# A change to a kernel

A Trainium2 kernel in raw Bass. Each change is traced through the code before it is run; then its result is given, and at the end why.

## The inputs

The reference program's inputs, by name, type and shape:

~~~text
x: float32 [3327, 128]
adj: float32 [3327, 3327]
L0_gnn_W: float32 [128, 128]
L0_gnn_b: float32 [128]
L1_gnn_cmt_weight: float32 [4096, 1]
L1_gnn_W: float32 [128, 128]
L1_gnn_a1: float32 [128, 1]
L1_gnn_a2: float32 [128, 1]
L2_gnn_node_weight: float32 [256, 128]
L2_gnn_node_bias: float32 [128]
L2_gnn_edge_weight: float32 [128, 128]
L2_gnn_edge_bias: float32 [128]
L3_gnn_gat_W: float32 [3, 128, 128]
L3_gnn_gat_a: float32 [3, 256, 1]
L3_gnn_edge_Wih: float32 [384, 128]
L3_gnn_edge_Whh: float32 [384, 128]
L3_gnn_edge_bih: float32 [384]
L3_gnn_edge_bhh: float32 [384]
L3_gnn_node_Wih: float32 [384, 128]
L3_gnn_node_Whh: float32 [384, 128]
L3_gnn_node_bih: float32 [384]
L3_gnn_node_bhh: float32 [384]
~~~

## The kernel

This version passes the check below. Parts that the changes do not touch are left out, as marked.

~~~python
from contextlib import ExitStack
import concourse.bass as bass
from concourse import mybir
from concourse.alu_op_type import AluOpType as ALU
ACT = mybir.ActivationFunctionType
AX = mybir.AxisListType
F32, BF16, F16, I8, I32 = (mybir.dt.float32, mybir.dt.bfloat16, mybir.dt.float16, mybir.dt.int8, mybir.dt.int32)
N, F = 3327, 128
P = 128
TILES = -(-N // P)
NP = TILES * P
GROUPS = TILES // 2
PAIRS = GROUPS // 2
GW = 2 * P
CHUNKS = GROUPS
CW = 2 * GW
HEADS = 3
ALPHA = 0.2
EPS = 1e-5
NO_EDGE = -127.0
CODE = 2.0 ** 46
PAD_SCORE = -1e38
MAX_WIDTH = 512
BLOCKS = [(o, min(MAX_WIDTH, NP - o)) for o in range(0, NP, MAX_WIDTH)]
G3 = 3 * F
VR = 6 * HEADS
def program(nc, d, out):
    ctx = ExitStack()
    with ctx:
        def sb(name, shape, dt=F32):
            return ctx.enter_context(nc.sbuf_tensor(name, shape, dt))
        def sem(name):
            return ctx.enter_context(nc.semaphore(name))
# ... lines 34 to 40 left out
        V = shared[0:VR, :]
        ring = sb("ring", [P, CHUNKS, CW])
        Pb = sb("Pb", [P, 2, 2, NP])
# ... lines 44 to 83 left out
        cols = sb("cols", [P, 16, TILES])
        rs, sd, D, dg, mn, nf1, zs, std, rstd, ndg, npos, fin, mean, var, diff, nneg = (cols[:, k, :] for k in range(16))
        m2 = sb("m2", [P, 2, 2])
        um = sb("um", [P, 2, 2])
        nm = sb("nm", [P, 2, 2])
        rz = sb("rz", [P, 2, 2])
        row = sb("row", [1, 4])
        flag = sb("flag", [1, 4], I32)
        ps = ctx.enter_context(nc.psum_tensor("ps", [P, 8, MAX_WIDTH], F32))
        def UA(par):
            return ps[:, par, 0:GW]
        def UP(par):
            return ps[:, 2 + par, 0:GW]
        def UN(par):
            return ps[:, 4 + par, 0:GW]
        def Z(par):
            return ps[:, 6 + par, 0:GW].rearrange("p (a f) -> p a f", a=2)
        def TB(k):
            return ps[:, 2 + k, :]
        def GT(par):
            return ps[:, 4 + 2 * par:6 + 2 * par, :]
        xT_kept = nc.dram_tensor("xT_kept", [P, NP], F32, kind="Internal").ap()
        ncodes = nc.dram_tensor("ncodes", [GROUPS, P, 2, NP], I8, kind="Internal").ap()
        codes = nc.dram_tensor("codes", [GROUPS, P, 2, NP], I8, kind="Internal").ap()
# ... lines 108 to 127 left out
        staged = sem("staged")
        hstaged = sem("hstaged")
        mask_done = sem("mask_done")
        u_done = sem("u_done")
        u_out = sem("u_out")
        z_done = sem("z_done")
        z_out = sem("z_out")
        y_done = sem("y_done")
        st_done = sem("st_done")
        mv_done = sem("mv_done")
        x_done = sem("x_done")
        turned = sem("turned")
        xT_done = sem("xT_done")
        cols_done = sem("cols_done")
        e_done = sem("e_done")
        e_out = sem("e_out")
        wk_in = sem("wk_in")
        s_done = sem("s_done")
        shifted = sem("shifted")
        leaky = sem("leaky")
        e_leaky = sem("e_leaky")
        p_done = sem("p_done")
        t_done = sem("t_done")
        q_done = sem("q_done")
        es_zero = sem("es_zero")
        mm_done = sem("mm_done")
        rz_done = sem("rz_done")
        pre_done = sem("pre_done")
        th_done = sem("th_done")
        gv = sem("gv")
        cand_done = sem("cand_done")
        n_done = sem("n_done")
        gru_done = sem("gru_done")
        un_out = sem("un_out")
        ncode_in = sem("ncode_in")
        ncoded = sem("ncoded")
        ncode_out = sem("ncode_out")
        spilled = sem("spilled")
        em_done = sem("em_done")
        em_out = sem("em_out")
        em_leaky = sem("em_leaky")
        nblock_in = [sem(f"nblock_in{b}") for b in range(4)]
        nstep = sem("nstep")
        xT_back = sem("xT_back")
        sync_passed = sem("sync_passed")
        vector_passed = sem("vector_passed")
        out_done = sem("out_done")
        block = ctx.enter_context(nc.Block())
        class Places:
            def __init__(self, order, buffers):
                self.order, self.buffers, self.lag = order, buffers, len(buffers) - 1
                assert len(order) == 2 * CHUNKS
            def at(self, par, c):
                return self.order[par * CHUNKS + c]
            def sbuf(self, par, c):
                return self.buffers[self.at(par, c)]
            def psum(self, par, c):
                return TB(self.at(par, c))
            def earlier(self, base, g, par, c):
                k = par * CHUNKS + c
                back = next(n for n in range(1, 2 * CHUNKS) if self.order[k - n] == self.order[k])
                if is_(g, 0) and back > c:
                    return base * CHUNKS
                return (base + g) * CHUNKS + c + 1 - back
        flat = lambda a: a[:].rearrange("p a n -> p (a n)")
        four_places = Places([0, 1, 2, 3] * 3 + [0, 1, 2] + [0, 1, 2, 3] * 2 + [0, 1, 2],
                             [qt[:, 0], qt[:, 1], flat(stage), flat(hstage)])
        two_places = Places([0, 1] * CHUNKS, [qt[:, 0], qt[:, 1]])
        nblock = hstage[:].rearrange("p a n -> p (a n)").bitcast(I8).rearrange("p (q w) -> p q w", q=4)
        class Cells:
            def __init__(self, space):
                cells = space[:, 4 * F:16 * F].rearrange("p (k a f) -> p k a f", k=6, a=2)
                self.pre = space[:, 0:4 * F].rearrange("p (a f) -> p a f", a=2)
                self.hn, self.inn, self.rh, self.cand, self.n, self.hm = (cells[:, k] for k in range(6))
        one_space = Cells(work)
        two_spaces = [Cells(ring[:, 4 * par:4 * par + 4].rearrange("p c w -> p (c w)")) for par in range(2)]
        USES = ((GROUPS + 1) // 2, GROUPS // 2)
        CONSTS = 4 + 4 * HEADS
        W_ALL = 16 * 19
        NB = len(BLOCKS)
        NSTEPS = 1 + 2 * NB
        def groups(eng, body):
            body(0, 0, 0)
            body(1, 1, 0)
            with eng.Fori(0, (GROUPS - 3) // 2) as i:
                body(i * 2 + 2, 0, i + 1)
                body(i * 2 + 3, 1, i + 1)
            body(GROUPS - 1, 0, GROUPS // 2)
        def is_(g, k):
            return isinstance(g, int) and g == k
        def either(eng, section):
            eng.wait_ge(flag_ready, 1)
            negative = eng.value_load(flag[0:1, 0:1], min_val=0, max_val=1)
            with eng.If(negative):
                section(True)
            with eng.Else():
                section(False)
        def passed(eng, s):
            eng.sem_inc(s, 1)
        def ge(eng, s, value):
            if not isinstance(value, int) or value > 0:
                eng.wait_ge(s, value)
        @block.sync
        def _(sp):
# ... lines 232 to 236 left out
            for e in range(2):
                k += [(gb[:, e, 0:3].rearrange("p a f -> p (a f)"), d["gbi"][e:e + 1].to_broadcast([P, G3])),
                      (stage[:, e], d["gbh"][e:e + 1, 0:2 * F].to_broadcast([P, 2 * F])),
                      (gb[:, e, 3], d["gbh"][e:e + 1, 2 * F:].to_broadcast([P, F]))]
            assert 16 * len(k) == W_ALL
            for dst, src in k:
                sp.dma_start(dst, src).then_inc(weights_in, 16)
            def nat_load(g, par):
                sp.dma_start(Pb[:, par], d["adj"][g]).then_inc(nat_in[par], 16)
            def nat(g, par, n):
                if not is_(g, 0) and not is_(g, GROUPS - 1):
                    sp.wait_ge(diag_done, g)
                    passed(sp, sync_passed)
                    sp.wait_ge(summed, g * 2)
                    passed(sp, sync_passed)
                    nat_load(g + 1, 1 - par)
                sp.wait_ge(coded, g + 1)
                passed(sp, sync_passed)
                sp.dma_start(codes[g], code[:, par]).then_inc(code_out[par], 16)
# ... lines 256 to 258 left out
            def ring_group(pas, g, free, before):
                for c in range(CHUNKS):
                    sp.wait_ge(free, before + c + 1)
                    if c == 0 or pas == 3:
                        passed(sp, sync_passed)
                    sp.dma_start(ring[:, c], d["adjT"][g, :, c]).then_inc(ring_in[c], 16)
            def ring_pass(pas):
                with sp.Fori(0, GROUPS) as g:
                    ring_group(pas, g, ring_free, (g + pas * GROUPS) * CHUNKS)
            def code_load(unit, g, par):
                ge(sp, s_done, (unit * GROUPS + g) * 2 if is_(g, 0) else (unit * GROUPS + g - 1) * 2)
                passed(sp, sync_passed)
                sp.dma_start(code[:, par], codes[g]).then_inc(code_in[par], 16)
# ... lines 272 to 288 left out
            def heads(negative):
                if negative:
                    sp.sem_inc(ncode_out, 16)
                    with sp.Fori(0, GROUPS) as g:
                        sp.wait_ge(ncoded, g * 2 + 2)
                        passed(sp, sync_passed)
                        sp.dma_start(Pb[:, 0], d["adj"][bass.ds(g, 1)].rearrange("o p a n -> (o p) a n")).then_inc(ncode_in, 16)
                        sp.wait_ge(ncoded, g * 2 + 4)
                        passed(sp, sync_passed)
# ... lines 298 to 301 left out
                with sp.Fori(0, HEADS) as k:
                    def head_group(g, par, n):
# ... lines 304 to 307 left out
                        if negative:
                            for tt in range(2):
                                for b, (o_, w) in enumerate(BLOCKS):
# ... lines 311 to 313 left out
                                    elif is_(g, 0) and tt == 0:
                                        sp.wait_ge(s_done, (k + 1) * TILES)
                                    else:
                                        sp.wait_ge(nstep, (t - 1) * NSTEPS + 2 * (b + NB - 4) + 3)
# ... lines 318 to 323 left out
                if negative:
                    sp.wait_ge(s_done, (HEADS + 1) * TILES)
                    sp.dma_start(xT[:], xT_kept).then_inc(spilled, 16)
                    sp.wait_ge(spilled, 32)
# ... lines 328 to 335 left out
        def _(pool):
            g_ = nc.gpsimd
            g_.memset(ones[:], 1.0).then_inc(consts, 1)
            pool.wait_ge(consts, 1)
            g_.affine_select(out=ident[:], in_=ones[:], compare_op=ALU.is_equal, fill=0.0, base=0,
                             pattern=[[-1, P]], channel_multiplier=1).then_inc(consts, 1)
            for k in range(2 * HEADS):
                g_.affine_select(out=sel[:, k], in_=ones[0:VR], compare_op=ALU.is_ge, fill=0.0, base=-3 * k,
                                 pattern=[[0, P]], channel_multiplier=1).then_inc(consts, 1)
            pool.wait_ge(consts, 2 + 2 * HEADS)
            for k in range(2 * HEADS):
                g_.affine_select(out=sel[:, k], in_=sel[:, k], compare_op=ALU.is_ge, fill=0.0, base=3 * k + 2,
                                 pattern=[[0, P]], channel_multiplier=-1).then_inc(consts, 1)
            g_.tensor_copy(identb[:], ident[:]).then_inc(consts, 1)
            g_.tensor_scalar(nident[:], ident[:], NO_EDGE, 0.0, ALU.mult, ALU.add).then_inc(consts, 1)
            pool.wait_ge(xs_done, TILES)
            def stage_x(g, par, n):
                if not is_(g, 0):
                    ge(pool, u_done, g - 1)
                g_.tensor_copy(stage[:, par].rearrange("p (a f) -> p a f", a=2),
                               xs[:, bass.ds(g * 2, 2)]).then_inc(staged, 1)
# ... lines 357 to 359 left out
            def stage_l3(g, par, n):
                if not is_(g, 0):
                    pool.wait_ge(z_done, 2 + 3 * GROUPS + g - 1)
                g_.tensor_copy(hstage[:, par], xT[:, bass.ds(g * GW, GW)])
                g_.tensor_tensor(stage[:, par].rearrange("p (a f) -> p a f", a=2), x[:, bass.ds(g * 2, 2)],
                                 ndg[:, bass.ds(g * 2, 2), None].to_broadcast([P, 2, F]), ALU.mult)
                g_.tensor_tensor(gstage[:, par], gs[:, bass.ds(g * 2, 2), 0:VR],
                                 npos[:, bass.ds(g * 2, 2), None].to_broadcast([P, 2, VR]), ALU.mult)
                op = g_.tensor_tensor(nstage[:, par], gs[:, bass.ds(g * 2, 2), VR // 2:],
                                      nneg[:, bass.ds(g * 2, 2), None].to_broadcast([P, 2, VR]), ALU.mult)
                op.then_inc(staged, 1)
# ... lines 371 to 380 left out
            def stage_gru(g, par, n):
                if not is_(g, 0):
                    pool.wait_ge(u_done, 7 * GROUPS + g - 1)
                g_.tensor_copy(stage[:, par].rearrange("p (a f) -> p a f", a=2),
                               es[:, bass.ds(g * 2, 2)]).then_inc(staged, 1)
                if not is_(g, 0):
                    pool.wait_ge(z_done, 2 + 7 * GROUPS + g - 1)
                g_.tensor_copy(hstage[:, par], xT[:, bass.ds(g * GW, GW)]).then_inc(hstaged, 1)
            groups(pool, stage_gru)
        @block.scalar
        def _(act):
            A_ = nc.scalar.activation
            def copy_u(seq, g, par, scale=1.0):
                act.wait_ge(u_done, seq * GROUPS + g + 1)
                act.wait_ge(z_done, seq * GROUPS + g + (2 if is_(g, 0) else 1))
                return A_(ub[:, par], UA(par), ACT.Copy, scale=scale)
            def roots(layer):
                act.wait_ge(mv_done, layer + 1)
                A_(std[:, :], var[:, :], ACT.Sqrt, bias=epsc[:], scale=1 / F).then_inc(root, 1)
            def turn_copies(first):
                for b, (o_, w) in enumerate(BLOCKS):
                    act.wait_ge(turned, first + b + 1)
                    A_(xT[:, o_:o_ + w], ps[:, b % 4, 0:w], ACT.Copy).then_inc(xT_done, 1)
            def score_copies(before):
                for b, (o_, w) in enumerate(BLOCKS):
                    act.wait_ge(e_done, before + b + 1)
                    A_(ebc[:, o_:o_ + w], ps[:, 4 + b % 2, 0:w], ACT.Copy, scale=1 / CODE).then_inc(e_out, 1)
            def sums(g, par, n):
                act.wait_ge(nat_in[par], (n + 1) * 16)
                for tt in range(2):
                    ge(act, summed, g * 2 + tt)
                    A_(ps[:].rearrange("p a b -> p (a b)")[:, 0:NP], Pb[:, par, tt], ACT.Copy,
                       accum_out=rs[:, bass.ds(g * 2 + tt, 1)]).then_inc(summed, 1)
            groups(act, sums)
            act.wait_ge(summed, TILES)
            act.wait_ge(consts, 1)
            A_(sd[:, :], rs[:, :], ACT.Sqrt, bias=ones[:, 0:1]).then_inc(root, 1)
            groups(act, lambda g, par, n: copy_u(0, g, par).then_inc(u_out, 1))
            roots(0)
            turn_copies(0)
            score_copies(0)
            act.wait_ge(small, F1_READY)
            def probs(g, par, n):
                for tt in range(2):
                    t = g * 2 + tt
                    act.wait_ge(s_done, t + 1)
                    f = nf1[:, bass.ds(t, 1)]
                    A_(um[:, par, tt:tt + 1], m2[:, par, tt:tt + 1], ACT.Identity, bias=f)
                    A_(Pb[:, par, tt], Pb[:, par, tt], ACT.Identity, bias=f).then_inc(shifted, 1)
                    act.wait_ge(leaky, t + 1)
                    A_(Pb[:, par, tt], Pb[:, par, tt], ACT.Exp, bias=nm[:, par, tt:tt + 1], scale=-1.0,
                       accum_out=zs[:, bass.ds(t, 1)]).then_inc(p_done, 1)
                if not is_(g, 0):
                    copy_u(1, g - 1, 1 - par).then_inc(u_out, 1)
            groups(act, probs)
            copy_u(1, GROUPS - 1, 0).then_inc(u_out, 1)
            roots(1)
            def copies2(g, par, n):
                copy_u(2, g, par)
                A_(upb[:, par], UP(par), ACT.Copy).then_inc(u_out, 1)
            groups(act, copies2)
            roots(2)
            turn_copies(NB)
            def gru_tanh(e, g, w):
                act.wait_ge(pre_done, e * GROUPS + g + 1)
                A_(w.pre, w.pre, ACT.Tanh, scale=0.5).then_inc(th_done, 1)
            def gru_cand(e, g, w):
                act.wait_ge(cand_done, e * GROUPS + g + 1)
                A_(w.n, w.cand, ACT.Tanh).then_inc(n_done, 1)
            def copies3(g, par, n):
                if not is_(g, 0):
                    gru_tanh(0, g - 1, one_space)
                    gru_cand(0, g - 1, one_space)
                copy_u(3, g, par)
                A_(V[:, bass.ds(g * GW, GW)], UP(par)[0:VR], ACT.Copy).then_inc(u_out, 1)
            groups(act, copies3)
            gru_tanh(0, GROUPS - 1, one_space)
            gru_cand(0, GROUPS - 1, one_space)
            with act.Fori(0, HEADS) as k:
                act.wait_ge(s_done, (k + 1) * TILES)
                score_copies((k + 1) * NB)
                def head_probs(g, par, n):
                    for tt in range(2):
                        act.wait_ge(s_done, (k + 1) * TILES + g * 2 + tt + 1)
                        A_(Pb[:, par, tt], Pb[:, par, tt], ACT.Exp, bias=m2[:, par, tt:tt + 1], scale=-1.0,
                           accum_out=zs[:, bass.ds(g * 2 + tt, 1)]).then_inc(p_done, 1)
                    if not is_(g, 0):
                        copy_u(k + 4, g - 1, 1 - par).then_inc(u_out, 1)
                groups(act, head_probs)
                copy_u(k + 4, GROUPS - 1, 0).then_inc(u_out, 1)
            def copies4(g, par, n):
                copy_u(7, g, par, scale=1.0 / HEADS).then_inc(u_out, 1)
                if not (is_(g, 0) or is_(g, 1)):
                    gru_cand(1, g - 2, two_spaces[par])
                if not is_(g, 0):
                    gru_tanh(1, g - 1, two_spaces[1 - par])
            groups(act, copies4)
            gru_cand(1, GROUPS - 2, two_spaces[1])
            gru_tanh(1, GROUPS - 1, two_spaces[0])
# ... lines 480 to 482 left out
        def _(pe):
# ... lines 484 to 493 left out
            def product(seq, g, par, mats):
                pe.wait_ge(u_out, seq * GROUPS + g + 1)
                pe.wait_ge(z_out, seq * GROUPS + g + (2 if is_(g, 0) else 1))
                for tt in range(2):
                    for k, (u, w) in enumerate(mats(par)):
                        last = mm(Z(par)[:, tt], lhsT=u[:, tt * P:(tt + 1) * P], rhs=w, start=(k == 0),
                                  stop=(k == len(mats(par)) - 1))
                last.then_inc(z_done, 1)
            def u_finished(count):
                pe.wait_ge(ring_free, (count + 1) * CHUNKS)
                pe.sem_inc(u_done, 1)
            def turn(first, before):
                for b, (o_, w) in enumerate(BLOCKS):
                    pe.wait_ge(x_done, first + (o_ + w) // P)
                    if b >= 4:
                        pe.wait_ge(xT_done, before + b - 3)
                    for q in range(w // P):
                        last = nc.tensor.transpose(ps[:, b % 4, q * P:(q + 1) * P], x[:, o_ // P + q], ident[:])
                    last.then_inc(turned, 1)
            def scores(weight, src, before, ready=None):
                for b, (o_, w) in enumerate(BLOCKS):
                    if ready is not None:
                        pe.wait_ge(xT_done, ready + b + 1)
                    ge(pe, e_out, before + b - 1)
                    mm(ps[:, 4 + b % 2, 0:w], lhsT=weight, rhs=src[:, o_:o_ + w], start=True,
                       stop=True).then_inc(e_done, 1)
            pe.wait_ge(xs_done, TILES)
            def dense0(g, par, n):
                for c in range(CHUNKS):
                    if c == CHUNKS - 1:
                        pe.wait_ge(staged, g + 1)
                        for tt in range(2):
                            mm(UA(par)[:, tt * P:(tt + 1) * P], lhsT=stage[:, par, tt * P:(tt + 1) * P], rhs=ident[:],
                               start=False, stop=False)
                    pe.wait_ge(ring_in[c], (g + 1) * 16)
                    for jj in range(2):
                        last = mm(UA(par), lhsT=xs[:, 2 * c + jj], rhs=ring[:, c, jj * GW:(jj + 1) * GW],
                                  start=(c == 0 and jj == 0), stop=(c == CHUNKS - 1 and jj == 1))
                    last.then_inc(ring_free, 1)
                    if c == 1 and not is_(g, 0):
                        product(0, g - 1, 1 - par, lambda q: [(ub[:, q], W0[:])])
                u_finished(g + 1)
            groups(pe, dense0)
            product(0, GROUPS - 1, 0, lambda q: [(ub[:, q], W0[:])])
            def attention(seq, unit, w, places):
                base = unit * GROUPS
                def turn_chunk(g, par, c):
                    k = (base + g) * CHUNKS + c
                    if c == 0:
                        pe.wait_ge(p_done, (base + g) * 2 + 2)
                    ge(pe, q_done, places.earlier(base, g, par, c))
                    for jj in range(2):
                        for tt in range(2):
                            last = nc.tensor.transpose(places.psum(par, c)[:, (2 * jj + tt) * P:(2 * jj + tt + 1) * P],
                                                       Pb[:, par, tt, (2 * c + jj) * P:(2 * c + jj + 1) * P], ident[:])
                    last.then_inc(t_done, 1)
                def use_chunk(g, par, c):
                    pe.wait_ge(q_done, (base + g) * CHUNKS + c + 1)
                    for jj in range(2):
                        last = mm(UA(par), lhsT=x[:, 2 * c + jj], rhs=places.sbuf(par, c)[:, jj * GW:(jj + 1) * GW],
                                  start=(c == 0 and jj == 0), stop=(c == CHUNKS - 1 and jj == 1))
                    last.then_inc(mm_done, 1)
                    if c == CHUNKS - 1:
                        pe.wait_ge(mm_done, (base + g + 1) * CHUNKS)
                        pe.sem_inc(u_done, 1)
                def body(g, par, n):
                    for c in range(CHUNKS):
                        turn_chunk(g, par, c)
                        if c >= places.lag:
                            use_chunk(g, par, c - places.lag)
                        elif not is_(g, 0):
                            use_chunk(g - 1, 1 - par, CHUNKS - places.lag + c)
                        if c == 5 and not is_(g, 0):
                            product(seq, g - 1, 1 - par, lambda q: [(ub[:, q], w)])
                groups(pe, body)
                for c in range(CHUNKS - places.lag, CHUNKS):
                    use_chunk(GROUPS - 1, 0, c)
                product(seq, GROUPS - 1, 0, lambda q: [(ub[:, q], w)])
            turn(0, 0)
            pe.wait_ge(small, WREP_READY)
            scores(wrep[:], xT, 0, ready=0)
            for t in range(TILES):
                last = mm(ps[:, 6, t:t + 1], lhsT=xT[:, t * P:(t + 1) * P], rhs=w12[:, 0:1], start=True, stop=True)
            last.then_inc(cols_done, 1)
            attention(1, 0, W1[:], four_places)
            pe.wait_ge(x_done, 2 * TILES)
            pe.wait_ge(small, X16_READY)
            def layer2(negative):
                sums = lambda q: ([(ub[:, q], W2[:, 0]), (upb[:, q], W2[:, 1])] +
                                  ([(unb[:, q], W2[:, 2])] if negative else []))
                def product2(g, par):
                    if negative:
                        pe.wait_ge(un_out, g + 1)
                    product(2, g, par, sums)
                def dense2(g, par, n):
                    for c in range(CHUNKS):
                        pe.wait_ge(ring_in[c], (g + 1 + GROUPS) * 16)
                        pe.wait_ge(mask_done, g * CHUNKS + c + 1)
                        for jj in range(2):
                            cut = slice(jj * GW, (jj + 1) * GW)
                            first, final = (c == 0 and jj == 0), (c == CHUNKS - 1 and jj == 1)
                            for to, m in ((UP(par), mask), (UN(par), nmask))[:1 + negative]:
                                for k in range(2):
                                    mm(to, lhsT=x16[:, 2 * c + jj, k], rhs=m[:, (c + par) % 2, cut],
                                       start=first and k == 0, stop=final and k == 1)
                            last = mm(UA(par), lhsT=x[:, 2 * c + jj], rhs=ring[:, c, cut], start=first, stop=final)
                        last.then_inc(ring_free, 1)
                        if c == 1 and not is_(g, 0):
                            product2(g - 1, 1 - par)
                    u_finished(GROUPS + g + 1)
# ... lines 604 to 614 left out
            def gate_products(seq, e, g, par):
                pe.wait_ge(u_out, seq * GROUPS + g + 1)
                pe.wait_ge(z_out, seq * GROUPS + g + (2 if is_(g, 0) else 1))
                for tt in range(2):
                    cut = slice(tt * P, (tt + 1) * P)
                    gt = GT(par)[:, tt]
                    mm(gt[:, G3:4 * F], lhsT=hstage[:, par, cut], rhs=gru[:, 2 * e + 1, 2 * F:], start=True, stop=True)
                    mm(gt[:, 2 * F:G3], lhsT=ub[:, par, cut], rhs=gru[:, 2 * e, 2 * F:], start=True, stop=True)
                    mm(gt[:, 0:2 * F], lhsT=ub[:, par, cut], rhs=gru[:, 2 * e, 0:2 * F], start=True, stop=False)
                    last = mm(gt[:, 0:2 * F], lhsT=hstage[:, par, cut], rhs=gru[:, 2 * e + 1, 0:2 * F], start=False,
                              stop=True)
                last.then_inc(z_done, 1)
            def layer3(negative):
                masked = ((mask, 0, gstage), (nmask, VR // 2, nstage))[:1 + negative]
                def dense3(g, par, n):
                    for c in range(CHUNKS):
# ... lines 631 to 639 left out
                        for jj in range(2):
                            cut = slice(jj * GW, (jj + 1) * GW)
                            first, final = (c == 0 and jj == 0), (c == CHUNKS - 1 and jj == 1)
                            for m, at, _ in masked:
                                mm(UP(par)[0:VR], lhsT=gs[:, 2 * c + jj, at:at + VR], rhs=m[:, (c + par) % 2, cut],
                                   start=first and at == 0, stop=final and m is masked[-1][0])
                            last = mm(UA(par), lhsT=x[:, 2 * c + jj], rhs=ring[:, c, cut], start=first, stop=final)
                        last.then_inc(ring_free, 1)
# ... lines 648 to 654 left out
            def heads(negative):
                with pe.Fori(0, HEADS) as k:
                    pe.wait_ge(wk_in, k + 1)
                    scores(selk[:, 0], V, (k + 1) * NB)
                    if negative:
                        pe.wait_ge(e_out, (k + 2) * NB)
                        for b, (o_, w) in enumerate(BLOCKS):
                            if b >= 2:
                                pe.wait_ge(em_out, k * NB + b - 1)
                            mm(ps[:, 4 + b % 2, 0:w], lhsT=selk[:, 1], rhs=V[:, o_:o_ + w], start=True,
                               stop=True).then_inc(em_done, 1)
                    attention(k + 4, k + 1, wk[:], two_places if negative else four_places)
            either(pe, heads)
            def node(g, par, n):
                pe.wait_ge(staged, 2 * GROUPS + g + 1)
                for tt in range(2):
                    cut = slice(tt * P, (tt + 1) * P)
                    last = nc.tensor.transpose(UA(par)[:, cut], stage[:, par, cut], ident[:])
                last.then_inc(u_done, 1)
                if not is_(g, 0):
                    pe.wait_ge(hstaged, g)
                    gate_products(7, 1, g - 1, 1 - par)
# ... lines 677 to 681 left out
        def _(ve):
            v = nc.vector
            steps = [0]
            def step(ins):
                ins.then_inc(small, 1)
                steps[0] += 1
                ve.wait_ge(small, steps[0])
# ... lines 689 to 700 left out
            def scan(g, par, n):
                ve.wait_ge(nat_in[par], (n + 1) * 16)
                ge(ve, diag_done, g)
                v.tensor_reduce(mn[:, bass.ds(g * 2, 2)], Pb[:, par], AX.X, ALU.min)
                ge(ve, code_out[par], n * 16)
                v.tensor_scalar(code[:, par], Pb[:, par], 0.0, NO_EDGE, ALU.is_le, ALU.mult).then_inc(coded, 1)
                for tt in range(2):
                    op = v.tensor_tensor(hb[:, tt], Pb[:, par, tt, bass.ds(g * GW + tt * P, P)], ident[:], ALU.mult)
                op.then_inc(diag_prod, 1)
                ve.wait_ge(coded, g + 1)
# ... lines 711 to 732 left out
            def tile(a, t):
                return a[:, bass.ds(t, 1)].rearrange("p o f -> p (o f)")
            def column(a, t):
                return a[:, bass.ds(t, 1)]
            def statistics(layer, g):
                ve.wait_ge(y_done, layer * GROUPS + g + 1)
                passed(ve, vector_passed)
                for tt in range(2):
                    op = v.bn_stats(tile(stats, g * 2 + tt), tile(y, g * 2 + tt))
                op.then_inc(st_done, 1)
            def residual(seq, layer, g):
                ve.wait_ge(z_out, 2 + seq * GROUPS + g + 1)
                v.tensor_tensor(y[:, bass.ds(g * 2, 2)], hb[:], x[:, bass.ds(g * 2, 2)], ALU.add).then_inc(y_done, 1)
                statistics(layer, g)
# ... lines 747 to 750 left out
                v.tensor_tensor(var[:, :], stats[:, :, 2], stats[:, :, 5], ALU.add)
                step(v.tensor_tensor(diff[:, :], a, b, ALU.subtract))
                v.tensor_scalar(mean[:, :], mean[:, :], 0.5, None, ALU.mult)
                step(v.scalar_tensor_tensor(diff[:, :], diff[:, :], F / 4, diff[:, :], ALU.mult, ALU.mult))
                v.tensor_tensor(var[:, :], var[:, :], diff[:, :], ALU.add).then_inc(mv_done, 1)
                ve.wait_ge(root, layer + 2)
                step(v.reciprocal(rstd[:, :], std[:, :]))
                for t in range(TILES):
                    v.tensor_scalar(tile(x, t), tile(y, t), column(mean, t), column(rstd, t), ALU.subtract,
                                    ALU.mult).then_inc(x_done, 1)
            def finish0(g, par, n):
                ve.wait_ge(z_done, 2 + g + 1)
                for tt in range(2):
                    op = v.scalar_tensor_tensor(hb[:, tt], Z(par)[:, tt], column(D, g * 2 + tt), b0[:], ALU.mult, ALU.add)
                op.then_inc(z_out, 1)
                ve.wait_ge(z_out, 2 + g + 1)
                v.scalar_tensor_tensor(y[:, bass.ds(g * 2, 2)], hb[:], 0.0, x[:, bass.ds(g * 2, 2)], ALU.max,
                                       ALU.add).then_inc(y_done, 1)
                statistics(0, g)
            groups(ve, finish0)
            norm(0)
            def attention(unit, times_A, finish, negative=False):
                base = unit * GROUPS
                places = two_places if negative else four_places
                def negative_scores(g, par, tt):
                    t = ((unit - 1) * GROUPS + g) * 2 + tt
                    for b, (o_, w) in enumerate(BLOCKS):
                        q = (b + tt * NB) % 4
                        uses = [(i + j * NB) % 4 for j in range(2) for i in range(NB)]
                        before = uses[:b + tt * NB].count(q)
                        ve.wait_ge(nblock_in[q], (((unit - 1) * GROUPS + g) * uses.count(q) + before + 1) * 16)
                        tmp = stage[:].rearrange("p a n -> p (a n)")[:, 0:w]
                        v.scalar_tensor_tensor(tmp, nblock[:, q, 0:w], -CODE, xT[:, o_:o_ + w], ALU.mult,
                                               ALU.subtract).then_inc(nstep, 1)
                        ve.wait_ge(nstep, t * NSTEPS + 2 * b + 2)
                        v.tensor_tensor(Pb[:, par, tt, o_:o_ + w], Pb[:, par, tt, o_:o_ + w], tmp, ALU.min).then_inc(nstep, 1)
                        ve.wait_ge(nstep, t * NSTEPS + 2 * b + 3)
                    v.tensor_reduce(m2[:, par, tt:tt + 1], Pb[:, par, tt], AX.X, ALU.min).then_inc(s_done, 1)
                def score(g, par, n, tt):
                    t = (base + g) * 2 + tt
                    if tt == 0:
                        ve.wait_ge(code_in[par], (unit * USES[par] + n + 1) * 16)
                    if is_(g, 0) and tt == 0 and times_A:
                        ve.wait_ge(e_leaky, unit * NB)
                    passed(ve, vector_passed)
                    v.tensor_tensor_reduce(Pb[:, par, tt], code[:, par, tt], ebc[:], -CODE, 3e38, ALU.add, ALU.min,
                                           m2[:, par, tt:tt + 1]).then_inc(nstep if negative else s_done, 1)
                    if negative:
                        ve.wait_ge(nstep, ((unit - 1) * TILES + g * 2 + tt) * NSTEPS + 1)
                        negative_scores(g, par, tt)
                def leaky_relu(g, par, tt):
                    t = g * 2 + tt
                    ve.wait_ge(shifted, t + 1)
                    v.scalar_tensor_tensor(nm[:, par, tt:tt + 1], um[:, par, tt:tt + 1], ALPHA, um[:, par, tt:tt + 1],
                                           ALU.mult, ALU.min)
                    v.scalar_tensor_tensor(Pb[:, par, tt], Pb[:, par, tt], ALPHA, Pb[:, par, tt], ALU.mult,
                                           ALU.min).then_inc(leaky, 1)
                def copy_chunk(g, par, c):
                    k = (base + g) * CHUNKS + c
                    ve.wait_ge(t_done, k + 1)
                    ge(ve, mm_done, places.earlier(base, g, par, c))
                    dst, src = places.sbuf(par, c), places.psum(par, c)
                    if times_A:
                        ve.wait_ge(ring_in[c], ((unit - 1) * GROUPS + g + 1 + 3 * GROUPS) * 16)
                        op = v.tensor_tensor(dst, src, ring[:, c], ALU.mult)
                    else:
                        op = v.tensor_copy(dst, src)
                    op.then_inc(q_done, 1)
                    if times_A:
                        ve.wait_ge(q_done, k + 1)
                        ve.sem_inc(ring_free_v, 1)
                def body(g, par, n):
                    score(g, par, n, 0)
                    if not is_(g, 0):
                        for c in range(CHUNKS):
                            copy_chunk(g - 1, 1 - par, c)
                            if c == 3:
                                score(g, par, n, 1)
                            if c == 4 and not times_A:
                                leaky_relu(g, par, 0)
                            if c == 7 and not times_A:
                                leaky_relu(g, par, 1)
                            if c == 9 and not is_(g, 1):
                                finish(g - 2, par)
                    else:
                        score(g, par, n, 1)
                        if not times_A:
                            leaky_relu(g, par, 0)
                            leaky_relu(g, par, 1)
                groups(ve, body)
                for c in range(CHUNKS):
                    copy_chunk(GROUPS - 1, 0, c)
                    if c == 8:
                        finish(GROUPS - 2, 1)
                finish(GROUPS - 1, 0)
            ve.wait_ge(cols_done, 1)
            step(v.tensor_scalar(nf1[:, :], ps[:, 6, 0:TILES], -1.0, None, ALU.mult))
            check(steps[0], F1_READY)
            ve.wait_ge(e_out, NB)
            step(v.memset(ebc[:, N:NP], PAD_SCORE / CODE))
            def finish1(g, par):
                ve.wait_ge(z_done, 2 + GROUPS + g + 1)
                ge(ve, rz_done, g)
                v.reciprocal(rz[:, par], zs[:, bass.ds(g * 2, 2)]).then_inc(rz_done, 1)
                ve.wait_ge(rz_done, g + 1)
                for tt in range(2):
                    op = v.tensor_scalar(hb[:, tt], Z(par)[:, tt], rz[:, par, tt:tt + 1], 0.0, ALU.mult, ALU.max)
                op.then_inc(z_out, 1)
                residual(1, 1, g)
            attention(0, False, finish1)
            norm(1)
            ve.wait_ge(x_done, 2 * TILES)
            step(v.tensor_copy(x16[:, :, 0], x[:]))
            step(v.tensor_tensor(x16[:, :, 1], x[:], x16[:, :, 0], ALU.subtract))
            check(steps[0], X16_READY)
            def masks(pas, g, par, c, negative):
                k = (pas * GROUPS + g) * CHUNKS + c
                ve.wait_ge(ring_in[c], (g + 1 + pas * GROUPS) * 16)
                ve.wait_ge(ring_free, k + CHUNKS - 1)
                if negative:
                    v.tensor_scalar(nmask[:, (c + par) % 2], ring[:, c], 0.0, None, ALU.is_lt)
                v.tensor_scalar(mask[:, (c + par) % 2], ring[:, c], 0.0, None, ALU.is_gt).then_inc(mask_done, 1)
            def finish2(g, par):
                ve.wait_ge(z_done, 2 + 2 * GROUPS + g + 1)
                for tt in range(2):
                    op = v.scalar_tensor_tensor(hb[:, tt], b2[:], column(dg, g * 2 + tt), Z(par)[:, tt], ALU.mult, ALU.add)
                op.then_inc(z_out, 1)
                residual(2, 2, g)
            def layer2(negative):
                def copy_un(g, par):
                    if negative:
                        ve.wait_ge(u_done, 2 * GROUPS + g + 1)
                        v.tensor_copy(unb[:, par], UN(par)).then_inc(un_out, 1)
                def body2(g, par, n):
                    for c in range(CHUNKS):
                        masks(1, g, par, c, negative)
                        if c == 0 and not is_(g, 0):
                            copy_un(g - 1, 1 - par)
                        if c == 6 and not is_(g, 0):
                            finish2(g - 1, 1 - par)
                groups(ve, body2)
# ... lines 892 to 906 left out
            def gru_a(seq, e, g, par, w, before):
                ve.wait_ge(z_done, 2 + seq * GROUPS + g + 1)
                ge(ve, gru_done, before)
                bias = gb[:, e].rearrange("p a f -> p (a f)")
                gt = GT(par)
                def b_(lo, hi):
                    return bias[:, None, lo:hi].to_broadcast([P, 2, hi - lo])
                v.tensor_tensor(w.pre, gt[:, :, 0:2 * F], b_(0, 2 * F), ALU.add).then_inc(pre_done, 1)
                v.tensor_tensor(w.hn, gt[:, :, G3:4 * F], b_(G3, 4 * F), ALU.add)
                v.tensor_tensor(w.inn, gt[:, :, 2 * F:G3], b_(2 * F, G3), ALU.add).then_inc(z_out, 1)
            def gru_b(seq, e, g, w):
                k = e * GROUPS + g
                ve.wait_ge(th_done, k + 1)
                ve.wait_ge(z_out, 2 + seq * GROUPS + g + 1)
                v.scalar_tensor_tensor(w.rh, w.pre[:, :, 0:F], 1.0, w.hn, ALU.add, ALU.mult).then_inc(gv, 1)
                ve.wait_ge(gv, k * 4 + 1)
                v.scalar_tensor_tensor(w.cand, w.rh, 0.5, w.inn, ALU.mult, ALU.add).then_inc(cand_done, 1)
            def gru_c(e, g, w, base):
                k = e * GROUPS + g
                ve.wait_ge(n_done, k + 1)
# ... lines 927 to 936 left out
            def layer3(negative):
                def body3(g, par, n):
                    for c in range(CHUNKS):
                        masks(2, g, par, c, negative)
                        if not is_(g, 0):
                            if c == 4:
                                gru_a(3, 0, g - 1, 1 - par, one_space, g - 1)
                            if c == 7:
                                gru_b(3, 0, g - 1, one_space)
                            if c == 10:
                                gru_c(0, g - 1, one_space, x)
                groups(ve, body3)
# ... lines 949 to 953 left out
            def heads(negative):
                if negative:
                    ve.sem_inc(ncoded, 2)
                    with ve.Fori(0, GROUPS) as g:
                        ve.wait_ge(ncode_in, (g + 1) * 16)
                        ve.wait_ge(ncode_out, g * 16 + 16)
                        v.tensor_scalar(code[:, 0], Pb[:, 0], 0.0, NO_EDGE, ALU.is_ge, ALU.mult).then_inc(ncoded, 1)
                        ve.wait_ge(ncoded, g * 2 + 3)
                        for tt in range(2):
# ... lines 963 to 966 left out
                with ve.Fori(0, HEADS) as k:
# ... lines 968 to 980 left out
                    def finish_head(g, par):
                        ve.wait_ge(z_done, 2 + (k + 4) * GROUPS + g + 1)
                        ve.wait_ge(rz_done, (k + 1) * GROUPS + g)
                        v.reciprocal(rz[:, par], zs[:, bass.ds(g * 2, 2)]).then_inc(rz_done, 1)
                        ve.wait_ge(rz_done, (k + 1) * GROUPS + g + 1)
                        for tt in range(2):
                            op = v.scalar_tensor_tensor(tile(es, g * 2 + tt), Z(par)[:, tt], rz[:, par, tt:tt + 1],
                                                        tile(es, g * 2 + tt), ALU.mult, ALU.add)
                        op.then_inc(z_out, 1)
                    attention(k + 1, True, finish_head, negative)
            either(ve, heads)
            def node_stats(g):
                ve.wait_ge(gru_done, GROUPS + g + 1)
                passed(ve, vector_passed)
                for tt in range(2):
                    op = v.bn_stats(tile(stats, g * 2 + tt), tile(y, g * 2 + tt))
                op.then_inc(st_done, 1)
            def body4(g, par, n):
                early = is_(g, 0) or is_(g, 1)
                if not early:
                    gru_c(1, g - 2, two_spaces[par], y)
                if not is_(g, 0):
                    gru_b(7, 1, g - 1, two_spaces[1 - par])
                if not early:
                    node_stats(g - 2)
                gru_a(7, 1, g, par, two_spaces[par], GROUPS if early else GROUPS + g - 1)
# ... lines 1007 to 1013 left out
def check(got, want):
    assert got == want, (got, want)
WREP_READY = 5
MIN_READY = 7
F1_READY = 16
X16_READY = 22
GS_READY = 31
def kernel(**inputs):
# ... lines 1022 to 1024 left out
    def get(name):
        return np.asarray(inputs[name])
# ... lines 1027 to 1050 left out
    d = {k[3:]: nc.dram_tensor(k, a.shape, mybir.dt.from_np(a.dtype), kind="ExternalInput").ap()
         for k, a in arrays.items()}
    out = nc.dram_tensor("out", (N, F), F32, kind="ExternalOutput").ap()
# ... lines 1054 to 1056 left out
~~~

## The check

Each version is built for the chip and then run in the instruction-level simulator with its race detector on. The run must end, and the outputs must be finite and agree with the reference within bounds. A version can fail by a data race, a semaphore race, a deadlock, NaN or inf, wrong values, a read of memory that it has not written, or a refusal by the build. The simulator fills memory that was never written with NaN and refuses most reads of bytes that still belong to an earlier tile.

## Change 1, to the kernel above

~~~diff
--- before.py
+++ after.py
@@ -149,6 +149,7 @@
         p_done = sem("p_done")
         t_done = sem("t_done")
         q_done = sem("q_done")
+        q_done_s = sem("q_done_s")
         es_zero = sem("es_zero")
         mm_done = sem("mm_done")
         rz_done = sem("rz_done")
@@ -183,12 +184,30 @@
                 return self.buffers[self.at(par, c)]
             def psum(self, par, c):
                 return TB(self.at(par, c))
+            def back(self, par, c):
+                k = par * CHUNKS + c
+                return next(n for n in range(1, 2 * CHUNKS) if self.order[k - n] == self.order[k])
             def earlier(self, base, g, par, c):
-                k = par * CHUNKS + c
-                back = next(n for n in range(1, 2 * CHUNKS) if self.order[k - n] == self.order[k])
+                back = self.back(par, c)
                 if is_(g, 0) and back > c:
                     return base * CHUNKS
                 return (base + g) * CHUNKS + c + 1 - back
+        SCALAR_COPIES = (0, 3, 6, 9)
+        VECTOR_COPIES = [c for c in range(CHUNKS) if c not in SCALAR_COPIES]
+        def wait_copied(eng, unit, g, c):
+            if isinstance(unit, int) and unit == 0:
+                s, own = (q_done_s, SCALAR_COPIES) if c in SCALAR_COPIES else (q_done, VECTOR_COPIES)
+                eng.wait_ge(s, g * len(own) + list(own).index(c) + 1)
+            else:
+                eng.wait_ge(q_done, GROUPS * len(VECTOR_COPIES) + ((unit - 1) * GROUPS + g) * CHUNKS + c + 1)
+        def wait_bank(eng, unit, g, par, c, places):
+            back = places.back(par, c)
+            if c >= back:
+                wait_copied(eng, unit, g, c - back)
+            elif not is_(g, 0):
+                wait_copied(eng, unit, g - 1, c - back + CHUNKS)
+            elif not isinstance(unit, int):
+                wait_copied(eng, unit, -1, CHUNKS - 1)
         flat = lambda a: a[:].rearrange("p a n -> p (a n)")
         four_places = Places([0, 1, 2, 3] * 3 + [0, 1, 2] + [0, 1, 2, 3] * 2 + [0, 1, 2],
                              [qt[:, 0], qt[:, 1], flat(stage), flat(hstage)])
@@ -420,19 +439,42 @@
             turn_copies(0)
             score_copies(0)
             act.wait_ge(small, F1_READY)
+            def copy_chunk1(g, par, c):
+                act.wait_ge(t_done, g * CHUNKS + c + 1)
+                ge(act, mm_done, four_places.earlier(0, g, par, c))
+                A_(four_places.sbuf(par, c), four_places.psum(par, c), ACT.Copy).then_inc(q_done_s, 1)
+            def shift(g, par, tt):
+                t = g * 2 + tt
+                act.wait_ge(s_done, t + 1)
+                f = nf1[:, bass.ds(t, 1)]
+                A_(um[:, par, tt:tt + 1], m2[:, par, tt:tt + 1], ACT.Identity, bias=f)
+                A_(Pb[:, par, tt], Pb[:, par, tt], ACT.Identity, bias=f).then_inc(shifted, 1)
+            def prob(g, par, tt):
+                t = g * 2 + tt
+                act.wait_ge(leaky, t + 1)
+                A_(Pb[:, par, tt], Pb[:, par, tt], ACT.Exp, bias=nm[:, par, tt:tt + 1], scale=-1.0,
+                   accum_out=zs[:, bass.ds(t, 1)]).then_inc(p_done, 1)
             def probs(g, par, n):
-                for tt in range(2):
-                    t = g * 2 + tt
-                    act.wait_ge(s_done, t + 1)
-                    f = nf1[:, bass.ds(t, 1)]
-                    A_(um[:, par, tt:tt + 1], m2[:, par, tt:tt + 1], ACT.Identity, bias=f)
-                    A_(Pb[:, par, tt], Pb[:, par, tt], ACT.Identity, bias=f).then_inc(shifted, 1)
-                    act.wait_ge(leaky, t + 1)
-                    A_(Pb[:, par, tt], Pb[:, par, tt], ACT.Exp, bias=nm[:, par, tt:tt + 1], scale=-1.0,
-                       accum_out=zs[:, bass.ds(t, 1)]).then_inc(p_done, 1)
-                if not is_(g, 0):
-                    copy_u(1, g - 1, 1 - par).then_inc(u_out, 1)
+                if is_(g, 0):
+                    shift(g, par, 0)
+                    shift(g, par, 1)
+                    prob(g, par, 0)
+                    prob(g, par, 1)
+                    return
+                copy_chunk1(g - 1, 1 - par, SCALAR_COPIES[0])
+                shift(g, par, 0)
+                if not is_(g, 1):
+                    copy_u(1, g - 2, par).then_inc(u_out, 1)
+                copy_chunk1(g - 1, 1 - par, SCALAR_COPIES[1])
+                shift(g, par, 1)
+                copy_chunk1(g - 1, 1 - par, SCALAR_COPIES[2])
+                prob(g, par, 0)
+                copy_chunk1(g - 1, 1 - par, SCALAR_COPIES[3])
+                prob(g, par, 1)
             groups(act, probs)
+            copy_u(1, GROUPS - 2, 1).then_inc(u_out, 1)
+            for c in SCALAR_COPIES:
+                copy_chunk1(GROUPS - 1, 0, c)
             copy_u(1, GROUPS - 1, 0).then_inc(u_out, 1)
             roots(1)
             def copies2(g, par, n):
@@ -541,14 +583,14 @@
                     k = (base + g) * CHUNKS + c
                     if c == 0:
                         pe.wait_ge(p_done, (base + g) * 2 + 2)
-                    ge(pe, q_done, places.earlier(base, g, par, c))
+                    wait_bank(pe, unit, g, par, c, places)
                     for jj in range(2):
                         for tt in range(2):
                             last = nc.tensor.transpose(places.psum(par, c)[:, (2 * jj + tt) * P:(2 * jj + tt + 1) * P],
                                                        Pb[:, par, tt, (2 * c + jj) * P:(2 * c + jj + 1) * P], ident[:])
                     last.then_inc(t_done, 1)
                 def use_chunk(g, par, c):
-                    pe.wait_ge(q_done, (base + g) * CHUNKS + c + 1)
+                    wait_copied(pe, unit, g, c)
                     for jj in range(2):
                         last = mm(UA(par), lhsT=x[:, 2 * c + jj], rhs=places.sbuf(par, c)[:, jj * GW:(jj + 1) * GW],
                                   start=(c == 0 and jj == 0), stop=(c == CHUNKS - 1 and jj == 1))
@@ -772,6 +814,7 @@
             def attention(unit, times_A, finish, negative=False):
                 base = unit * GROUPS
                 places = two_places if negative else four_places
+                own = range(CHUNKS) if times_A else VECTOR_COPIES
                 def negative_scores(g, par, tt):
                     t = ((unit - 1) * GROUPS + g) * 2 + tt
                     for b, (o_, w) in enumerate(BLOCKS):
@@ -817,28 +860,28 @@
                         op = v.tensor_copy(dst, src)
                     op.then_inc(q_done, 1)
                     if times_A:
-                        ve.wait_ge(q_done, k + 1)
+                        wait_copied(ve, unit, g, c)
                         ve.sem_inc(ring_free_v, 1)
                 def body(g, par, n):
                     score(g, par, n, 0)
-                    if not is_(g, 0):
-                        for c in range(CHUNKS):
-                            copy_chunk(g - 1, 1 - par, c)
-                            if c == 3:
-                                score(g, par, n, 1)
-                            if c == 4 and not times_A:
-                                leaky_relu(g, par, 0)
-                            if c == 7 and not times_A:
-                                leaky_relu(g, par, 1)
-                            if c == 9 and not is_(g, 1):
-                                finish(g - 2, par)
-                    else:
+                    if is_(g, 0):
                         score(g, par, n, 1)
                         if not times_A:
                             leaky_relu(g, par, 0)
                             leaky_relu(g, par, 1)
+                        return
+                    for c in own:
+                        copy_chunk(g - 1, 1 - par, c)
+                        if c == 2:
+                            score(g, par, n, 1)
+                        if c == 5 and not times_A:
+                            leaky_relu(g, par, 0)
+                        if c == 8 and not times_A:
+                            leaky_relu(g, par, 1)
+                        if c == 10 and not is_(g, 1):
+                            finish(g - 2, par)
                 groups(ve, body)
-                for c in range(CHUNKS):
+                for c in own:
                     copy_chunk(GROUPS - 1, 0, c)
                     if c == 8:
                         finish(GROUPS - 2, 1)
~~~

### Trace

1. Hunks in order.
 - New semaphore `q_done_s`.
 - `Places.back` is split out of `earlier`. `SCALAR_COPIES = (0, 3, 6, 9)`, `VECTOR_COPIES` (nine chunks), `wait_copied` and `wait_bank` are added.
 - Scalar: `copy_chunk1` reads banks 2 to 5 and writes qt/stage/hstage. `shift` and `prob` are separated. `copy_u` of unit 0 moves from `g - 1` to `g - 2`, and the tail gains copies.
 - PE: `turn_chunk` and `use_chunk` use the new waits.
 - Vector: the copied chunks are `own`. The interleave points become 2, 5, 8 and 10. The wait before `ring_free_v` is rewritten.

2. Constants: TILES = 26, GROUPS = CHUNKS = 13, NB = 7. `four_places.order` gives par 0: 0 1 2 3 0 1 2 3 0 1 2 3 0, and par 1: 1 2 0 1 2 3 0 1 2 3 0 1 2. Backs for par 0 are 3, 3, 3, 7, then 4. For par 1 they are 4, 4, 3, 3, 3, 7, then 4. `back` computes the same expression as before, so `earlier` is unchanged in value.

3. Do the copy counts match? In unit 0, q_done gains 9 a group (total 117) and q_done_s gains 4 (total 52). For g=0, c=1 waits q_done 1 and c=12 waits 9. For g=5, c=7 is index 4, so it waits 50 = 45 + 5. For g=12, c=9 waits q_done_s 52. In the heads, unit=1, g=0, c=0 waits 118 and the last chunk waits 117+169=286. At the head boundary `wait_copied(eng, unit, -1, 12)` gives 117 + (-1)*13 + 13 = 117 for unit 1 and 286 for unit 2. Both are exact. Each semaphore is raised by one engine in queue order, so no two sources compete.

4. Can PE overwrite a bank still being copied? `wait_bank` names the previous occupant and picks its engine's semaphore. Middle group g=4 (par 0), c=3, back 7: chunk 9 of g=3, scalar, q_done_s 16, which is right. Group g=5, c=2, back 3: chunk 12 of g=4, vector, q_done 45. Waiting for one occupant says nothing about the other engine's copies, but each bank has only that one occupant. At g=0 of unit 0 there is no wait for first uses. c=4 waits chunk 0 on q_done_s. Earlier users of banks 4 and 5 are `score_copies(0)`, ahead of p_done 2 through e_out, s_done and leaky. No bank conflict appears.

5. SBUF places written by two engines: scalar c=6, g=0 writes stage after `mm_done` 6+1-4 = 3, so the matmul of chunk 2 has read it. That matmul had waited for the vector copy. Scalar c=3, g=0 writes hstage with no mm wait (first use). All vector work before `score` reaches Scalar through s_done and leaky. The pool's stage_x contents were read by PE in dense0, whose results reached Vector. Later, stage_l3 by the pool follows layer 1 through its consumers, although the first waits at lines 357 to 359 are not printed. PE read hstage after the scalar copy, so any order after PE's or Vector's layer 1 end includes it.

6. Are Pb, m2, um and nm safe with the moved work? Vector's `score(g, par, n, 0)` overwrites Pb[par] used in g-2. Vector copied chunk 12 of g-2 after t_done reached its last count for that group, so every transpose of it is done. That also follows both `Exp` instructions through p_done, which covers nm and m2. `shift` overwrites um[par] after `prob(g-2)` waited for leaky. Chunk 12 staying with Vector is what keeps the first point true.

7. `copy_u(1, g - 2, par)`: at i=0 the argument is `i*2+2-2`, not an int, so `is_(g, 0)` is false and the z_done wait is 14 instead of 15. Does product(0, 12), which reads ub[:, 0], escape? `roots(0)` already waited for mv_done, which follows Vector's z_done 15 for group 12. The weaker number is covered. For g-2=6 the wait is 20 = 2+13+4+1, product(1, 4), correct.

8. UA(par) is now read later. PE writes UA(par) for group g only after `p_done` 2g+2. `copy_u(g-2)` precedes `prob(g, ...)` on Scalar, whose queue the Trainium skill describes as strict FIFO. PE's product(g-2) also waited on u_out in body g-1. During the copy PE writes the other UA bank. In the tail, group 11 sits in bank 1 and PE's group 12 in bank 0. Closed.

9. Deadlock, steady group g. PE in body g-1 reaches turn T once copies through T-3 are done, with product(g-2) after c=5.
 - Scalar: copy 0 (turn 0), shift 0 (score 0), copy_u(g-2) (u_done raised at PE c=2), copy 3 (turn 3 needs copy 0), shift 1 (score 1 after vector copy 2), copy 6 (needs copy 3 and product), prob 0 (leaky 0 after vector copy 5), copy 9 (needs copy 6), prob 1 (leaky 1 after vector copy 8).
 - Vector: copy 7 needs copy 4 and u_out, copy 10 needs 7, copy 12 needs scalar copy 9. Copy 9 needs leaky 0 only, so no cycle.
 - Prior group: PE c=0..2 uses chunks 10, 11 and 12, all vector, after leaky 1. They do not wait for the new p_done.

10. Ends. Group 0: shifts then probs; Vector gives score 0, score 1, leaky 0, leaky 1. That order runs through. Group 1 skips copy_u. Tail: copy_u(11) needs use(11, 12) at PE c=2 of group 12, before any group 12 copy is needed. Then copies 0, 3, 6, 9; Vector's c==8 calls finish(11), whose product ran at c=5; copy_u(12) last. u_out is raised 13 times in order.

11. Finish at c==10: does delayed z_out stall PE? product(g-1) in PE body g waits for finish(g-3), done in Vector body g-1. In body g, finish(g-2) needs a product from PE body g-1 at c=5, passed before turn 10. No cycle.

12. Heads: `own` is all chunks, so 2 and 10 occur. Score 1 comes one chunk earlier. The printed SP loop issues both tt block loads together; the ring part of head_group is left out, so that interplay cannot be fully traced. Pb[par] is free for tt=1 as in step 6. The wait before `ring_free_v` equals this copy's own q_done count. Any unprinted wait on q_done would see 52 fewer, and no printed line has one.

13. Legality: Scalar may read PSUM and write SBUF; shapes are 512 by 512, as for the vector copy. Copy, Identity and Exp were already used by this section. Does fp32 Copy change the value? Scale and bias are neutral, so no.

14. Weighing: no printed line gives a fault. The riskiest new access is Scalar's chunk copy beside PE's transposes, closed by `wait_bank(pe, unit, g, par, c, places)` with per-engine counts. The residual risk is in unprinted waits. The forecast is a pass.

Verdict before the run: it passes the check (chance of passing: 86 in 100).

### Result

The version passed the check.

## Why change 1 passed

A near version failed with a data race:

~~~text
RaceCondition: Single-core race (core 0)
WRITE(Pb) without proper synchronization with prior op READ(Pb) which is PE instruction #521, but this WRITE is only synchronized with PE instructions through #518.
Prior Instruction I-3501 :  PE Matmult wait:S[q_done]>=7 out=[dt.float32@ps_set+1024:[[4096, 128], [1, 128]]] in=[dt.float32@ident_set:[[128, 128], [1, 128]], dt.float32@Pb_set+3072:[[13312, 128], [1, 128]]] start_tensor_calc=True stop_tensor_calc=True is_transpose=True tile_size=(128, 128) tile_position=(0, 0) 
[cut]
~~~

From that version to this one:

~~~diff
--- before.py
+++ after.py
@@ -193,5 +193,5 @@
                     return base * CHUNKS
                 return (base + g) * CHUNKS + c + 1 - back
-        SCALAR_COPIES = (3, 6, 9, 12)
+        SCALAR_COPIES = (0, 3, 6, 9)
         VECTOR_COPIES = [c for c in range(CHUNKS) if c not in SCALAR_COPIES]
         def wait_copied(eng, unit, g, c):
@@ -456,19 +456,20 @@
                    accum_out=zs[:, bass.ds(t, 1)]).then_inc(p_done, 1)
             def probs(g, par, n):
-                shift(g, par, 0)
                 if is_(g, 0):
+                    shift(g, par, 0)
                     shift(g, par, 1)
                     prob(g, par, 0)
                     prob(g, par, 1)
                     return
+                copy_chunk1(g - 1, 1 - par, SCALAR_COPIES[0])
+                shift(g, par, 0)
                 if not is_(g, 1):
                     copy_u(1, g - 2, par).then_inc(u_out, 1)
-                copy_chunk1(g - 1, 1 - par, SCALAR_COPIES[0])
+                copy_chunk1(g - 1, 1 - par, SCALAR_COPIES[1])
                 shift(g, par, 1)
-                copy_chunk1(g - 1, 1 - par, SCALAR_COPIES[1])
+                copy_chunk1(g - 1, 1 - par, SCALAR_COPIES[2])
                 prob(g, par, 0)
-                copy_chunk1(g - 1, 1 - par, SCALAR_COPIES[2])
+                copy_chunk1(g - 1, 1 - par, SCALAR_COPIES[3])
                 prob(g, par, 1)
-                copy_chunk1(g - 1, 1 - par, SCALAR_COPIES[3])
             groups(act, probs)
             copy_u(1, GROUPS - 2, 1).then_inc(u_out, 1)
~~~

The split could most easily have broken at the reuse of `Pb[:, par]`. `score(g, par, n, 0)` overwrites that buffer, which PE's transposes of group g-2 read. No wait is written for this inside `score`. It rests on Vector having itself copied chunk 12 of g-2, after `ve.wait_ge(t_done, k + 1)`. For group 0 that is t_done 13, after the last transpose. `SCALAR_COPIES = (0, 3, 6, 9)` leaves chunk 12 with Vector.

The near version had `SCALAR_COPIES = (3, 6, 9, 12)`. Vector's last copy was then chunk 11, waiting only for t_done 12. The message fits. The read at `Pb_set+3072` is (2·12+0)·128, with par 0 and tt 0, so it is chunk 12's first transpose. Its `S[q_done]>=7` is the bank wait for chunk 8, the seventh of the near version's Vector chunks 0, 1, 2, 4, 5, 7, 8, 10, 11 in group 0. The unnamed write is likely group 2's `score` with tt = 0.

The deciding rule comes from the code and the message: a writer on another engine than the reader must have waited, itself or through another engine, for a count that shows the last read done.

On a chip. No chip run of this version is shown, and a pass in the simulator leaves that open.

The trace in hindsight. The forecast was right. Step 6 decided it: "Chunk 12 staying with Vector is what keeps the first point true". Step 14 ranked the bank access as riskiest instead.

Step 9 has false dependencies. "copies through T-3": before turn T, use of T-4 is required, and T-3 only where the bank's back is 3. "turn 3 needs copy 0" fails for par 0, whose back is 7. "copy 6 (needs copy 3": copy 2. "copy 7 needs copy 4": copy 3. "copy 10 needs 7": copy 6, apart from Vector's own queue order. "copy 9 (needs copy 6)": copy 5. "copy 12 needs scalar copy 9": copy 8. "They do not wait for the new p_done": `turn_chunk(g, par, 0)` waits p_done 2g+2 before those uses. The result settles the deadlock doubt.

Steps 5 and 12 rested partly on left-out lines. Step 13's "512 by 512" is wrong as a shape: source and destination are 128 partitions by 512 elements.

To carry over. When copies are split between two engines, check whether the last copy's wait also protected reuse of the source buffer, and keep that last copy on the engine that overwrites it or give that engine the final count.
